# A change to a kernel

A Trainium2 kernel in raw Bass. Each change is traced through the code before it is run; then its result is given, and at the end why.

## The inputs

From the reference program:

~~~python
kernel_name = 'mk_flamingo_gated_d1_seqx_r8_9073a9'
~~~

The reference program's inputs, by name, type and shape:

~~~text
x: float32 [32, 64, 512]
ctx_4096: float32 [32, 64, 512]
g_xattn: float32 [1]
g_ffn: float32 [1]
L0_xattn_Wq: float32 [4096, 512]
L0_xattn_Wk: float32 [1024, 512]
L0_xattn_Wv: float32 [1024, 512]
L0_xattn_Wd: float32 [512, 4096]
L0_ffn_gate_w: float32 [1792, 512]
L0_ffn_gate_su: float32 [1792, 4]
L0_ffn_gate_sv: float32 [4, 512]
L0_ffn_up_w: float32 [1792, 512]
L0_ffn_up_su: float32 [1792, 4]
L0_ffn_up_sv: float32 [4, 512]
L0_ffn_down_w: float32 [512, 1792]
L0_ffn_down_su: float32 [512, 4]
L0_ffn_down_sv: float32 [4, 1792]
~~~

## The kernel

This version passes the check below. Parts that the changes do not touch are left out, as marked.

~~~python
from contextlib import ExitStack
import concourse.bass as bass
from concourse import mybir
F32 = mybir.dt.float32
F32R = mybir.dt.float32r
ALU = mybir.AluOpType
ACT = mybir.ActivationFunctionType
AX = mybir.AxisListType
ds = bass.ds
P = 128
B, S, D = 32, 64, 512
T = B * S
TT = T // P
KC = D // P
HKV, G, DK = 8, 4, 128
C = 256
NCH = T // C
CB = C // S
CT = C // P
NU = HKV * NCH
NORM = NU - NCH + 3
I = 1792
NJ = I // P
NP = 3 * NJ
FC = 512
NFC = T // FC
FT = FC // P
NIG = NJ // 2
R = 4
SCALE = float(DK) ** -0.5
MASKED = -3.0e38
EPS = 1e-5
def bass_flamingo_gated_block(nc, x, ctx_t, g_xattn, g_ffn, w1, wq, wd, wf, sf_l, sf_r, out):
    with ExitStack() as es:
        def sb(name, shape, dt=F32, stack=es):
            return stack.enter_context(nc.sbuf_tensor(name, shape, dt))
        def sem(name):
            return es.enter_context(nc.semaphore(name))
        kd = nc.dram_tensor("k_scratch", [HKV, NCH, P, C], F32).ap()
        vd = nc.dram_tensor("v_scratch", [HKV, NCH, P, CT, DK], F32).ap()
        ed = nc.dram_tensor("ffn_eff_scratch", [NP, P, D], F32).ap()
# ... lines 42 to 44 left out
        tg = sb("tg", [P, 2])
# ... lines 46 to 56 left out
        X = sb("X", [P, TT, D])
# ... lines 58 to 71 left out
        with ExitStack() as two:
            wq_hi = sb("wq_hi", [P, G, KC, DK], F32R, two)
            wq_lo = sb("wq_lo", [P, G, KC, DK], F32R, two)
            wq_raw = sb("wq_raw", [P, G, KC, DK], F32, two)
            k_sb = sb("k_sb", [P, C], F32, two)
            v_sb = sb("v_sb", [P, CT, DK], F32, two)
            q_sb = sb("q_sb", [P, CB, G, S], F32, two)
            prob = sb("prob", [P, CB * G // 2, S], F32, two)
            wd_hi = sb("wd_hi", [P, 2, G, D], F32R, two)
            wd_lo = sb("wd_lo", [P, 2, G, D], F32R, two)
            wd_raw = sb("wd_raw", [P, G, D], F32, two)
            e_raw = sb("e_raw", [P, D], F32, two)
            e_eff = sb("e_eff", [P, D], F32, two)
            e_l = sb("e_l", [R, 4, P], F32, two)
            e_r = sb("e_r", [R, 4, P], F32, two)
            pt_sb = sb("pt_sb", [P, CT, G * S], F32, two)
            o_hi = sb("o_hi", [P, G, C], F32R, two)
            o_lo = sb("o_lo", [P, G, C], F32R, two)
        with ExitStack() as three:
# ... lines 91 to 99 left out
            sb("over_wd_lo1", [P, G, D], F32, three)
            dn_hi = [sb(f"dn_hi{t}", [P, D], F32R, three) for t in range(2)]
            dn_lo = [sb(f"dn_lo{t}", [P, D], F32R, three) for t in range(2)]
            sb("over_ffn_pieces", [P, 9, D], F32, three)
            f_raw = [sb(f"f_raw{t}", [P, 3, D], F32, three) for t in range(2)]
        bank = [es.enter_context(nc.psum_tensor(f"bank{i}", [P, 512], F32)) for i in range(8)]
        d_x = sem("d_x")
        d_g = sem("d_g")
        d_w1 = [sem(f"d_w1_{n}") for n in range(8)]
        d_c = sem("d_c")
        d_ko = [sem(f"d_ko{n}") for n in range(4)]
        d_vo = [sem(f"d_vo{n}") for n in range(2)]
        d_k, d_v, d_wq, d_wd = sem("d_k"), sem("d_v"), sem("d_wq"), sem("d_wd")
        d_e, d_eo = sem("d_e"), sem("d_eo")
        d_f = [sem(f"d_f{t}") for t in range(2)]
        d_out = sem("d_out")
        g_const, g_pow, g_clo = sem("g_const"), sem("g_pow"), sem("g_clo")
# ... lines 117 to 123 left out
        p_q, p_s, p_pt, p_o, p_y, p_e = sem("p_q"), sem("p_s"), sem("p_pt"), sem("p_o"), sem("p_y"), sem("p_e")
        a_q, a_exp, a_pt, a_o, a_wq, a_wd = (sem("a_q"), sem("a_exp"), sem("a_pt"), sem("a_o"), sem("a_wq"),
                                             sem("a_wd"))
        v_add, v_max, v_sub, v_sum, v_inv, v_p = (sem("v_add"), sem("v_max"), sem("v_sub"), sem("v_sum"),
                                                  sem("v_inv"), sem("v_p"))
        v_o, v_y, v_e = sem("v_o"), sem("v_y"), sem("v_e")
        p_g, p_d = sem("p_g"), sem("p_d")
        a_s, a_d = sem("a_s"), sem("a_d")
        a_f = [sem(f"a_f{t}") for t in range(2)]
        v_m, v_d, v_yf = sem("v_m"), sem("v_d"), sem("v_yf")
        def f32(ap):
            return ap.bitcast(F32)
        def three_pass(eng, to, pairs):
            terms = [t for (ah, al), (bh, bl) in pairs for t in ((ah, bh), (ah, bl), (al, bh))]
            for n, (a, b) in enumerate(terms):
                last = eng.matmul(to, a, b, start=(n == 0), stop=(n == len(terms) - 1))
            return last
# ... lines 141 to 156 left out
        def ln_pow(g, m):
            g.wait_ge(v_eps, m + 1)
            g.tensor_tensor(rstd[:, :], veps[:, :], neg_half[:, :], ALU.pow).then_inc(g_pow, 1)
# ... lines 160 to 173 left out
        def ln_hi(a, tile, n, bk):
            a.wait_ge(p_xt, n + 1)
            a.activation(xt_hi[:, :, ds(tile * P, P)], bk[:, :].rearrange("p (k t) -> p k t", k=KC),
                         ACT.Copy).then_inc(a_xt, 1)
        def ln_lo(v, tile, n, bk):
            v.wait_ge(a_xt, n + 1)
            v.tensor_tensor(xt_lo[:, :, ds(tile * P, P)], bk[:, :].rearrange("p (k t) -> p k t", k=KC),
                            f32(xt_hi[:, :, ds(tile * P, P)]), ALU.subtract).then_inc(v_xt, 1)
        block = es.enter_context(nc.Block())
        @block.sync
        def _(sp):
            def load_c(c):
                sp.wait_ge(a_chi, c)
                sp.wait_ge(g_clo, c)
                sp.dma_start(c_raw[:, :, :], ctx_t[ds(c, 1)].rearrange("a p k t -> (a p) k t")).then_inc(d_c, 16)
            def store_kv(c):
                for n in range(4):
                    sp.wait_ge(a_k, 4 * c + n + 1)
                    sp.dma_start(kd.rearrange("h c p t -> c p h t")[ds(c, 1)].rearrange("a p h t -> (a p) h t")
                                 [:, 2 * n:2 * n + 2, :],
                                 k_st[:, 2 * n:2 * n + 2, :]).then_inc(d_ko[n], 16)
                for n in range(2):
                    sp.wait_ge(v_v, 4 * c + 2 * n + 2)
                    sp.dma_start(vd.rearrange("h c p t d -> c p h (t d)")[ds(c, 1)]
                                 .rearrange("a p h n -> (a p) h n")[:, 4 * n:4 * n + 4, :],
                                 v_st[:, n, :, :, :].rearrange("p h t d -> p h (t d)")).then_inc(d_vo[n], 16)
            def load_w1(n):
                sp.dma_start(w1_raw[:, 2 * n:2 * n + 2, :],
                             w1[2 * n:2 * n + 2].rearrange("n p d -> p n d")).then_inc(d_w1[n], 16)
# ... lines 203 to 205 left out
            load_c(1)
            for n in range(4, 8):
                load_w1(n)
            for n in range(4):
                sp.dma_start(X[:, 4 * n:4 * n + 4, :], x[4 * n:4 * n + 4].rearrange("n p d -> p n d")).then_inc(d_x, 16)
            sp.dma_start(graw[:, 0:1], g_xattn[None, :].to_broadcast([P, 1])).then_inc(d_g, 16)
            sp.dma_start(graw[:, 1:2], g_ffn[None, :].to_broadcast([P, 1])).then_inc(d_g, 16)
            with sp.Fori(0, NCH - 2) as c:
                load_c(c + 2)
                store_kv(c)
            store_kv(NCH - 2)
            def load_k(u):
                sp.dma_start(k_sb[:, :], kd.rearrange("h c p t -> (h c) p t")[ds(u, 1)]
                             .rearrange("a p t -> (a p) t")).then_inc(d_k, 16)
            def load_v(u):
                sp.dma_start(v_sb[:, :, :], vd.rearrange("h c p t d -> (h c) p t d")[ds(u, 1)]
                             .rearrange("a p t d -> (a p) t d")).then_inc(d_v, 16)
            def load_e(m):
                sp.dma_start(e_raw[:, :], wf[ds(m, 1)].rearrange("a p d -> (a p) d")).then_inc(d_e, 16)
                sp.dma_start(e_l[:, :, :], sf_l[ds(m, 1)].rearrange("a r s d -> (a r) s d")).then_inc(d_e, 16)
                sp.dma_start(e_r[:, :, :], sf_r[ds(m, 1)].rearrange("a r s d -> (a r) s d")).then_inc(d_e, 16)
            for n in range(4):
                sp.wait_ge(d_ko[n], 16 * (NCH - 1))
            for n in range(2):
                sp.wait_ge(d_vo[n], 16 * (NCH - 1))
            sp.wait_ge(p_k, 4 * NCH)
            load_k(0)
            load_v(0)
            store_kv(NCH - 1)
            sp.wait_ge(p_v, 4 * NCH)
            load_e(0)
            def unit_dmas(i, with_e, more_e):
                if with_e:
                    sp.wait_ge(v_e, i + 1)
                    sp.dma_start(ed[ds(i, 1)].rearrange("a p d -> (a p) d"), e_eff[:, :]).then_inc(d_eo, 16)
                    if more_e:
                        load_e(i + 1)
                sp.wait_ge(p_o, 2 * i)
                sp.dma_start(v_sb[:, :, :], vd.rearrange("h c p t d -> (h c) p t d")[ds(i, 1)]
                             .rearrange("a p t d -> (a p) t d")).then_inc(d_v, 16)
                sp.wait_ge(p_s, i + 1)
                load_k(i + 1)
            sp.wait_ge(v_e, 1)
            sp.dma_start(ed[0], e_eff[:, :]).then_inc(d_eo, 16)
            load_e(1)
            for n in range(4):
                sp.wait_ge(d_ko[n], 16 * NCH)
            for n in range(2):
                sp.wait_ge(d_vo[n], 16 * NCH)
            sp.wait_ge(p_s, 1)
            load_k(1)
            with sp.Fori(1, NP - 1) as i:
                unit_dmas(i, True, True)
            unit_dmas(NP - 1, True, False)
            def load_f(ig, t):
                sp.dma_start(f_raw[t][:, :, :], ed.rearrange("(j n) p d -> j p n d", n=3)[ds(2 * ig + t, 1)]
                             .rearrange("a p n d -> (a p) n d")).then_inc(d_f[t], 16)
            sp.wait_ge(d_eo, 16 * NP)
            for t in range(2):
                load_f(0, t)
            with sp.Fori(NP, NU - 1) as i:
                unit_dmas(i, False, False)
            sp.wait_ge(p_o, 2 * (NU - 1))
            load_v(NU - 1)
            with sp.Fori(1, NIG) as ig:
                for t in range(2):
                    sp.wait_ge(g_f[t], 3 * ig)
                    load_f(ig, t)
            with sp.Fori(0, NFC) as c:
                sp.wait_ge(v_yf, FT * ((NIG - 1) * NFC + c + 1))
                sp.dma_start(out[ds(FT * c, FT)].rearrange("n p d -> p n d"),
                             X[:, ds(FT * c, FT), :]).then_inc(d_out, 16)
            sp.wait_ge(d_out, 16 * NFC)
        @block.tensor
        def _(pe):
            pe.wait_ge(g_const, 6)
# ... lines 282 to 305 left out
            def transposes(m):
                for p in range(2):
                    ln_transpose(pe, 2 * m + p, p, bank[4 + p], 2)
# ... lines 309 to 321 left out
            def queries(u):
# ... lines 323 to 326 left out
                for e in range(G):
# ... lines 328 to 333 left out
                    if e % 2:
                        last.then_inc(p_q, 1)
            def effective(m):
                pe.wait_ge(d_e, 48 * (m + 1))
                if not (isinstance(m, int) and m == 0):
                    pe.wait_ge(v_e, m)
                for s in range(4):
                    last = pe.matmul(bank[3][:, s * P:(s + 1) * P], e_l[:, s, :], e_r[:, s, :], start=True, stop=True)
                last.then_inc(p_e, 1)
            def prob_transposes(u):
                pe.wait_ge(v_p, u + 1)
                for s in range(4):
                    last = pe.transpose(bank[2][:, s * P:(s + 1) * P],
                                        prob[:, 2 * s:2 * s + 2, :].rearrange("p b k -> p (b k)"), ident[:, :])
                last.then_inc(p_pt, 1)
            def output(u, t):
                if t == 0:
# ... lines 351 to 354 left out
                if not (isinstance(u, int) and u == 0):
                    pe.wait_ge(v_y, 2 * u + t - 1)
                three_pass(pe, bank[6 + t][:, :],
                           [((o_hi[:, e, t * P:(t + 1) * P], o_lo[:, e, t * P:(t + 1) * P]),
                             (wd_hi[:, ds(par, 1), e, :].rearrange("p a d -> p (a d)"),
                              wd_lo[:, ds(par, 1), e, :].rearrange("p a d -> p (a d)"))) for e in range(G)]
                           ).then_inc(p_y, 1)
            def weighted_values(u):
                pe.wait_ge(a_pt, u + 1)
                pe.wait_ge(d_v, 16 * (u + 1))
                if not (isinstance(u, int) and u == 0):
                    pe.wait_ge(v_o, 2 * u)
                for b in range(2):
                    for t in range(CT):
                        last = pe.matmul(bank[4 + b][:, t * 256:(t + 1) * 256], v_sb[b * S:(b + 1) * S, t, :],
                                         pt_sb[b * S:(b + 1) * S, t, :], start=True, stop=True)
                    last.then_inc(p_o, 1)
            def scores(u):
                pe.wait_ge(a_q, 2 * u + 2)
                pe.wait_ge(d_k, 16 * (u + 1))
                if not (isinstance(u, int) and u == 0):
                    pe.wait_ge(a_pt, u)
                for t in range(CT):
                    for e in range(2):
                        for b in range(2):
                            n = (t * 2 + e) * 2 + b
                            cb = 2 * t + b
                            last = pe.matmul(bank[2][:, n * S:(n + 1) * S],
                                             q_sb[:, cb, 2 * e:2 * e + 2, :].rearrange("p e s -> p (e s)"),
                                             k_sb[:, cb * S:(cb + 1) * S], start=True, stop=True)
                last.then_inc(p_s, 1)
            def step(i, with_e=False, norm_of=None):
                if not (isinstance(i, int) and i >= NU):
                    queries(i)
                if with_e:
                    effective(i)
                if norm_of is not None:
                    ln_transpose(pe, 2 * norm_of + TT, 0, bank[3], 1)
                output(i - 2, 0)
                if not (isinstance(i, int) and i > NU):
                    prob_transposes(i - 1)
                output(i - 2, 1)
                if norm_of is not None:
                    ln_transpose(pe, 2 * norm_of + TT + 1, 1, bank[3], 1)
                if not (isinstance(i, int) and i > NU):
                    weighted_values(i - 1)
                if not (isinstance(i, int) and i >= NU):
                    scores(i)
# ... lines 403 to 425 left out
            def gate_up(ig, c, t):
                u = NFC * ig + c
                if isinstance(ig, int) and ig == 0:
                    pe.wait_ge(a_xt, TT + FT * (c + 1))
                    pe.wait_ge(v_xt, TT + FT * (c + 1))
                pe.wait_ge(g_f[t], 3 * ig + 2)
                if not (isinstance(u, int) and u == 0):
                    pe.wait_ge(v_m, 2 * u + t - 1)
                at = ds(c * FC, FC)
                for n in range(2):
                    last = three_pass(pe, bank[2 * t + n][:, :],
                                      [((gu_hi[t][:, n, k, :], gu_lo[t][:, n, k, :]), (xt_hi[:, k, at], xt_lo[:, k, at]))
                                       for k in range(KC)])
                last.then_inc(p_g, 1)
            def down(ig, c, t):
# ... lines 441 to 443 left out
                for n in range(FT):
                    if t == 0 and not (isinstance(u, int) and u == 0):
                        pe.wait_ge(v_yf, FT * (u - 1) + n + 1)
                    for q, (a, w) in enumerate(((d_hi, dn_hi), (d_hi, dn_lo), (d_lo, dn_hi))):
                        last = pe.matmul(bank[4 + n][:, :], a[t][:, n * P:(n + 1) * P], w[t][:, :],
                                         start=(t == 0 and q == 0), stop=(t == 1 and q == 2))
                last.then_inc(p_d, 1)
            pe.wait_ge(a_q, 2 * NU)
            pe.wait_ge(a_pt, NU)
            gate_up(0, 0, 0)
            pe.wait_ge(v_o, 2 * NU)
            transposes(TT - 1)
            pe.wait_ge(v_y, 2 * NU)
            gate_up(0, 0, 1)
            pe.wait_ge(v_xt, 2 * TT)
            down(0, 0, 0)
            with pe.Fori(1, NFC) as c:
# ... lines 461 to 476 left out
        def _(a):
# ... lines 478 to 500 left out
            def norm_hi(m):
                for p in range(2):
                    ln_hi(a, 2 * m + p, 2 * m + p, bank[4 + p])
# ... lines 504 to 515 left out
            def split_queries(h):
                a.wait_ge(d_wq, 16 * (h + 1))
                if not (isinstance(h, int) and h == 0):
                    a.wait_ge(p_q, 2 * NCH * h)
                for e in range(G):
                    a.activation(wq_hi[:, e, :, :].rearrange("p k d -> p (k d)"),
                                 wq_raw[:, e, :, :].rearrange("p k d -> p (k d)"), ACT.Copy).then_inc(a_wq, 1)
# ... lines 523 to 527 left out
            def split_weights(h):
                split_queries(h)
                split_output(h)
            def queries_out(u):
                if not (isinstance(u, int) and u == 0):
                    a.wait_ge(p_s, u)
                for n in range(2):
                    a.wait_ge(p_q, 2 * u + n + 1)
                    a.activation(q_sb[:, :, 2 * n:2 * n + 2, :].rearrange("p b e s -> p e b s"),
                                 bank[n][:, :].rearrange("p (e b s) -> p e b s", e=2, b=CB),
                                 ACT.Copy).then_inc(a_q, 1)
            def exponentials(u):
                a.wait_ge(v_sub, u + 1)
                a.activation(prob[:, :, :], prob[:, :, :], ACT.Exp, scale=SCALE).then_inc(a_exp, 1)
            def probs_out(u):
                a.wait_ge(p_pt, u + 1)
                if not (isinstance(u, int) and u == 0):
                    a.wait_ge(p_o, 2 * u)
                a.activation(pt_sb[:, :, :].rearrange("p t k -> p (t k)"), bank[2][:, :], ACT.Copy).then_inc(a_pt, 1)
            def out_hi(u):
                if not (isinstance(u, int) and u == 0):
                    a.wait_ge(p_y, 2 * u)
                for b in range(2):
                    a.wait_ge(p_o, 2 * u + b + 1)
                    a.activation(o_hi[:, :, :].rearrange("p e (t b s) -> p b t e s", t=CT, b=2)[:, b],
                                 bank[4 + b][:, :].rearrange("p (t e s) -> p t e s", t=CT, e=G),
                                 ACT.Copy).then_inc(a_o, 1)
            def split_gu(ig, t):
                a.wait_ge(d_f[t], 16 * (ig + 1))
                if not (isinstance(ig, int) and ig == 0):
                    a.wait_ge(p_g, 2 * NFC * ig - 1 + t)
                for n in range(2):
                    a.activation(gu_hi[t][:, n, :, :].rearrange("p k d -> p (k d)"), f_raw[t][:, n, :],
                                 ACT.Copy).then_inc(a_f[t], 1)
            def split_dn(ig, t):
                if not (isinstance(ig, int) and ig == 0):
                    a.wait_ge(p_d, 2 * NFC * ig - 1 + t)
                a.activation(dn_hi[t][:, :], f_raw[t][:, 2, :], ACT.Copy).then_inc(a_f[t], 1)
            a.wait_ge(p_k, 4 * NCH)
            split_queries(0)
# ... lines 568 to 574 left out
                a.wait_ge(d_ko[n], 16 * NCH)
            for n in range(2):
                a.wait_ge(d_vo[n], 16 * NCH)
            def step(q, norm_of=None, norm_before=True):
                if not (isinstance(q, int) and q > NU + 1):
                    probs_out(q - 2)
                if norm_of is not None and norm_before:
                    ln_hi(a, 2 * norm_of - 1, 2 * norm_of - 1 + TT, bank[3])
                if not (isinstance(q, int) and q > NU + 1):
                    out_hi(q - 2)
                if not (isinstance(q, int) and q > NU):
                    exponentials(q - 1)
                if not (isinstance(q, int) and q >= NU):
                    queries_out(q)
                if norm_of is not None:
                    ln_hi(a, 2 * norm_of, 2 * norm_of + TT, bank[3])
# ... lines 591 to 611 left out
            def silu_and_hi(u, t):
                a.wait_ge(p_g, 2 * u + t + 1)
                if not (isinstance(u, int) and u == 0):
                    a.wait_ge(v_m, 2 * u + t - 1)
                a.activation(s_sb[t][:, :], bank[2 * t][:, :], ACT.Silu).then_inc(a_s, 1)
                a.wait_ge(v_m, 2 * u + t + 1)
                if not (isinstance(u, int) and u == 0):
                    a.wait_ge(p_d, 2 * u + t - 1)
                a.activation(d_hi[t][:, :], d_sb[t][:, :], ACT.Copy).then_inc(a_d, 1)
            def group(ig, first, last):
                for c in (0, None, NFC - 1):
                    if c is None:
                        with a.Fori(1, NFC - 1) as c:
                            for t in range(2):
                                silu_and_hi(NFC * ig + c, t)
                        continue
                    for t in range(2):
                        silu_and_hi(NFC * ig + c, t)
                        if c == 0 and t == 0 and first:
                            norm_hi_last()
                        if c == 0 and not first:
                            split_dn(ig, t)
                        if c == NFC - 1 and not last:
                            split_gu(ig + 1, t)
            def norm_hi_last():
                for p in range(2):
                    ln_hi(a, TT - 2 + p, 2 * TT - 2 + p, bank[4 + p])
# ... lines 639 to 643 left out
        def _(v):
# ... lines 645 to 659 left out
            def values_out(c, first):
                for n in range(4):
                    half, t = n // 2, n % 2
                    v.wait_ge(p_v, 4 * c + n + 1)
                    if not first:
                        v.wait_ge(d_vo[half], 16 * c)
                    v.tensor_copy(v_st[:, half, :, t, :], bank[2 + t][:, :].rearrange("p (h d) -> p h d", h=4))\
                     .then_inc(v_v, 1)
            def norm(tile, m):
                ln_stats(v, tile, m)
                ln_apply(v, tile, m)
            def norm_lo(m):
                for p in range(2):
                    ln_lo(v, 2 * m + p, 2 * m + p, bank[4 + p])
            values_out(0, True)
            v.wait_ge(d_x, 64)
            norm(0, 0)
            values_out(1, False)
            with v.Fori(2, NCH) as c:
                norm_lo(c - 2)
                values_out(c, False)
# ... lines 681 to 684 left out
            def masked_minus_max(u):
                v.wait_ge(p_s, u + 1)
                if not (isinstance(u, int) and u == 0):
                    v.wait_ge(p_pt, u)
                v.tensor_tensor(prob[:, :, :], bank[2][:, :].rearrange("p (n k) -> p n k", k=S),
                                mask[:, :].rearrange("p (o k) -> p o k", o=1).broadcast_to(rows),
                                ALU.add).then_inc(v_add, 1)
                v.wait_ge(v_add, u + 1)
                v.tensor_reduce(row_max[:, :], prob[:, :, :], AX.X, ALU.max).then_inc(v_max, 1)
                v.wait_ge(v_max, u + 1)
                v.tensor_tensor(prob[:, :, :], prob[:, :, :],
                                row_max[:, :].rearrange("p (n o) -> p n o", o=1).broadcast_to(rows),
                                ALU.subtract).then_inc(v_sub, 1)
            def normalised(u):
                v.wait_ge(a_exp, u + 1)
                v.tensor_reduce(row_sum[:, :], prob[:, :, :], AX.X, ALU.add).then_inc(v_sum, 1)
                v.wait_ge(v_sum, u + 1)
                v.reciprocal(row_inv[:, :], row_sum[:, :]).then_inc(v_inv, 1)
                v.wait_ge(v_inv, u + 1)
                v.tensor_tensor(prob[:, :, :], prob[:, :, :],
                                row_inv[:, :].rearrange("p (n o) -> p n o", o=1).broadcast_to(rows),
                                ALU.mult).then_inc(v_p, 1)
            def effective(m):
                v.wait_ge(p_e, m + 1)
                if not (isinstance(m, int) and m == 0):
                    v.wait_ge(d_eo, 16 * m)
                v.tensor_tensor(e_eff[:, :], bank[3][:, :], e_raw[:, :], ALU.mult).then_inc(v_e, 1)
            def out_lo(u):
                if not (isinstance(u, int) and u == 0):
                    v.wait_ge(p_y, 2 * u)
                for b in range(2):
                    v.wait_ge(a_o, 2 * u + b + 1)
                    part = [o[:, :, :].rearrange("p e (t b s) -> p b t e s", t=CT, b=2)[:, b] for o in (o_lo, o_hi)]
                    v.tensor_tensor(part[0], bank[4 + b][:, :].rearrange("p (t e s) -> p t e s", t=CT, e=G),
                                    f32(part[1]), ALU.subtract).then_inc(v_o, 1)
            def add_to_x(u):
                for t in range(CT):
                    v.wait_ge(p_y, 2 * u + t + 1)
                    at = X[:, ds(CT * (u % NCH) + t, 1), :].rearrange("p a d -> p (a d)")
                    v.scalar_tensor_tensor(at, bank[6 + t][:, :], tg[:, 0:1], at, ALU.mult, ALU.add).then_inc(v_y, 1)
            def step(i, with_e=False, norm_of=None, pair=None):
                if not (isinstance(i, int) and i > NU):
                    masked_minus_max(i - 1)
                    normalised(i - 1)
                if with_e:
                    effective(i)
                if norm_of is not None:
                    ln_lo(v, 2 * norm_of, 2 * norm_of + TT, bank[3])
                add_to_x(i - 2)
                if norm_of is not None:
                    ln_lo(v, 2 * norm_of + 1, 2 * norm_of + 1 + TT, bank[3])
                if not (isinstance(i, int) and i > NU):
                    out_lo(i - 1)
                if pair is not None:
                    v.wait_ge(v_y, 2 * (i - 1))
                    norm(2 * pair, pair + NCH)
            v.wait_ge(a_tanh, 1)
            effective(0)
            masked_minus_max(0)
            norm_lo(NCH - 1)
            normalised(0)
            effective(1)
            out_lo(0)
            with v.Fori(2, NP) as i:
                step(i, True)
            with v.Fori(NP, NORM - 1) as i:
                step(i)
            step(NORM - 1, pair=0)
# ... lines 753 to 756 left out
            def product(u, t):
                first = isinstance(u, int) and u == 0
                v.wait_ge(a_s, 2 * u + t + 1)
                if not first:
                    v.wait_ge(v_d, 2 * u + t - 1)
                v.tensor_tensor(d_sb[t][:, :], bank[2 * t + 1][:, :], s_sb[t][:, :], ALU.mult).then_inc(v_m, 1)
                v.wait_ge(a_d, 2 * u + t + 1)
                if not first:
                    v.wait_ge(p_d, 2 * u + t - 1)
                v.tensor_tensor(d_lo[t][:, :], d_sb[t][:, :], f32(d_hi[t][:, :]), ALU.subtract).then_inc(v_d, 1)
            def add_ffn(u):
                v.wait_ge(p_d, 2 * u + 2)
                for n in range(FT):
                    at = X[:, ds(FT * (u % NFC) + n, 1), :].rearrange("p a d -> p (a d)")
                    v.scalar_tensor_tensor(at, bank[4 + n][:, :], tg[:, 1:2], at, ALU.mult, ALU.add).then_inc(v_yf, 1)
            product(0, 0)
            for p in range(2):
# ... lines 774 to 790 left out
            def clo(c, p):
                g.wait_ge(a_chi, c + 1)
                g.tensor_tensor(c_lo[p][:, :, :], c_raw[:, :, :], f32(c_hi[p][:, :, :]), ALU.subtract).then_inc(g_clo, 1)
# ... lines 794 to 803 left out
            def load_queries(h):
                g.dma_start(wq_raw[:, :, :, :].rearrange("p e k d -> p (e k d)"),
                            wq[ds(h, 1)].rearrange("a p n -> (a p) n")).then_inc(d_wq, 16)
            def load_output(h):
                g.dma_start(wd_raw[:, :, :].rearrange("p e d -> p (e d)"),
                            wd[ds(h, 1)].rearrange("a p n -> (a p) n")).then_inc(d_wd, 16)
# ... lines 810 to 852 left out
def kernel(**inputs):
# ... lines 854 to 863 left out
    up = [K4(a[f"L0_ffn_{n}_w"].T).reshape(KC, P, NJ, P).transpose(2, 1, 0, 3).reshape(NJ, P, D) for n in ("gate", "up")]
    down = a["L0_ffn_down_w"].T.reshape(NJ, P, D)
    wf = np.stack([*up, down], 1).reshape(NP, P, D)
    left = [np.broadcast_to(a[f"L0_ffn_{n}_sv"].reshape(1, R, KC, P), (NJ, R, KC, P)) for n in ("gate", "up")]
    right = [np.broadcast_to(a[f"L0_ffn_{n}_su"].T.reshape(R, NJ, 1, P).transpose(1, 0, 2, 3), (NJ, R, KC, P))
             for n in ("gate", "up")]
    left.append(np.broadcast_to(a["L0_ffn_down_sv"].reshape(R, NJ, 1, P).transpose(1, 0, 2, 3), (NJ, R, KC, P)))
    right.append(np.broadcast_to(a["L0_ffn_down_su"].T.reshape(1, R, KC, P), (NJ, R, KC, P)))
    arrays = {
        "x": a["x"].reshape(TT, P, D), "ctx_t": ctx, "g_xattn": a["g_xattn"], "g_ffn": a["g_ffn"],
        "w1": np.concatenate([wk, wv]), "wq": wq, "wd": wd, "wf": wf,
        "sf_l": np.stack(left, 1).reshape(NP, R, KC, P), "sf_r": np.stack(right, 1).reshape(NP, R, KC, P),
    }
    arrays = {k: np.ascontiguousarray(v) for k, v in arrays.items()}
    nc = bacc.Bacc("TRN2", target_bir_lowering=False, num_devices=1)
    args = [nc.dram_tensor(f"in_{k}", v.shape, F32, kind="ExternalInput").ap() for k, v in arrays.items()]
    out = nc.dram_tensor("out", [TT, P, D], F32, kind="ExternalOutput").ap()
# ... lines 881 to 884 left out
~~~

## The check

Each version is built for the chip and then run in the instruction-level simulator with its race detector on. The run must end, and the outputs must be finite and agree with the reference within bounds. A version can fail by a data race, a semaphore race, a deadlock, NaN or inf, wrong values, a read of memory that it has not written, or a refusal by the build. The simulator fills memory that was never written with NaN and refuses most reads of bytes that still belong to an earlier tile.

## Change 1, to the kernel above

~~~diff
--- before.py
+++ after.py
@@ -74,7 +74,7 @@
             wq_lo = sb("wq_lo", [P, G, KC, DK], F32R, two)
             wq_raw = sb("wq_raw", [P, G, KC, DK], F32, two)
             k_sb = sb("k_sb", [P, C], F32, two)
-            v_sb = sb("v_sb", [P, CT, DK], F32, two)
+            v_raw = sb("v_raw", [P, CT, DK], F32, two)
             q_sb = sb("q_sb", [P, CB, G, S], F32, two)
             prob = sb("prob", [P, CB * G // 2, S], F32, two)
             wd_hi = sb("wd_hi", [P, 2, G, D], F32R, two)
@@ -82,9 +82,14 @@
             wd_raw = sb("wd_raw", [P, G, D], F32, two)
             e_raw = sb("e_raw", [P, D], F32, two)
             e_eff = sb("e_eff", [P, D], F32, two)
-            e_l = sb("e_l", [R, 4, P], F32, two)
-            e_r = sb("e_r", [R, 4, P], F32, two)
-            pt_sb = sb("pt_sb", [P, CT, G * S], F32, two)
+            el_raw = sb("el_raw", [P, P], F32, two)
+            er_raw = sb("er_raw", [P, D], F32, two)
+            el = sb("el", [P, P], F32R, two)
+            er = sb("er", [P, D], F32R, two)
+            pt_hi = sb("pt_hi", [P, CT, G * S], F32R, two)
+            pt_lo = sb("pt_lo", [P, CT, G * S], F32R, two)
+            v_hi = sb("v_hi", [P, CT, DK], F32R, two)
+            v_lo = sb("v_lo", [P, CT, DK], F32R, two)
             o_hi = sb("o_hi", [P, G, C], F32R, two)
             o_lo = sb("o_lo", [P, G, C], F32R, two)
         with ExitStack() as three:
@@ -100,8 +105,9 @@
             sb("over_wd_lo1", [P, G, D], F32, three)
             dn_hi = [sb(f"dn_hi{t}", [P, D], F32R, three) for t in range(2)]
             dn_lo = [sb(f"dn_lo{t}", [P, D], F32R, three) for t in range(2)]
-            sb("over_ffn_pieces", [P, 9, D], F32, three)
-            f_raw = [sb(f"f_raw{t}", [P, 3, D], F32, three) for t in range(2)]
+            f_raw = [sb(f"f_raw{t}", [P, 3, D], F32, three) for t in range(1)]
+            sb("over_attention_2", [P, 34, P], F32, three)
+            f_raw.append(sb("f_raw1", [P, 3, D], F32, three))
         bank = [es.enter_context(nc.psum_tensor(f"bank{i}", [P, 512], F32)) for i in range(8)]
         d_x = sem("d_x")
         d_g = sem("d_g")
@@ -110,7 +116,7 @@
         d_ko = [sem(f"d_ko{n}") for n in range(4)]
         d_vo = [sem(f"d_vo{n}") for n in range(2)]
         d_k, d_v, d_wq, d_wd = sem("d_k"), sem("d_v"), sem("d_wq"), sem("d_wd")
-        d_e, d_eo = sem("d_e"), sem("d_eo")
+        d_e, d_eo, d_lr = sem("d_e"), sem("d_eo"), sem("d_lr")
         d_f = [sem(f"d_f{t}") for t in range(2)]
         d_out = sem("d_out")
         g_const, g_pow, g_clo = sem("g_const"), sem("g_pow"), sem("g_clo")
@@ -126,11 +132,14 @@
                                              sem("a_wd"))
         v_add, v_max, v_sub, v_sum, v_inv, v_p = (sem("v_add"), sem("v_max"), sem("v_sub"), sem("v_sum"),
                                                   sem("v_inv"), sem("v_p"))
-        v_o, v_y, v_e = sem("v_o"), sem("v_y"), sem("v_e")
-        p_g, p_d = sem("p_g"), sem("p_d")
+        v_o, v_y, v_e, v_lr = sem("v_o"), sem("v_y"), sem("v_e"), sem("v_lr")
+        a_v, v_vl, v_pt = sem("a_v"), sem("v_vl"), sem("v_pt")
+        p_g, p_d, p_yf = sem("p_g"), sem("p_d"), sem("p_yf")
         a_s, a_d = sem("a_s"), sem("a_d")
         a_f = [sem(f"a_f{t}") for t in range(2)]
         v_m, v_d, v_yf = sem("v_m"), sem("v_d"), sem("v_yf")
+        def d_used(eng, u, t):
+            eng.wait_ge(p_d if t == 0 else p_yf, u if t == 0 else FT * u)
         def f32(ap):
             return ap.bitcast(F32)
         def three_pass(eng, to, pairs):
@@ -186,12 +195,13 @@
                 sp.wait_ge(a_chi, c)
                 sp.wait_ge(g_clo, c)
                 sp.dma_start(c_raw[:, :, :], ctx_t[ds(c, 1)].rearrange("a p k t -> (a p) k t")).then_inc(d_c, 16)
-            def store_kv(c):
+            def store_k(c):
                 for n in range(4):
                     sp.wait_ge(a_k, 4 * c + n + 1)
                     sp.dma_start(kd.rearrange("h c p t -> c p h t")[ds(c, 1)].rearrange("a p h t -> (a p) h t")
                                  [:, 2 * n:2 * n + 2, :],
                                  k_st[:, 2 * n:2 * n + 2, :]).then_inc(d_ko[n], 16)
+            def store_v(c):
                 for n in range(2):
                     sp.wait_ge(v_v, 4 * c + 2 * n + 2)
                     sp.dma_start(vd.rearrange("h c p t d -> c p h (t d)")[ds(c, 1)]
@@ -206,24 +216,30 @@
             load_c(1)
             for n in range(4, 8):
                 load_w1(n)
+            load_c(2)
+            store_k(0)
             for n in range(4):
                 sp.dma_start(X[:, 4 * n:4 * n + 4, :], x[4 * n:4 * n + 4].rearrange("n p d -> p n d")).then_inc(d_x, 16)
             sp.dma_start(graw[:, 0:1], g_xattn[None, :].to_broadcast([P, 1])).then_inc(d_g, 16)
             sp.dma_start(graw[:, 1:2], g_ffn[None, :].to_broadcast([P, 1])).then_inc(d_g, 16)
-            with sp.Fori(0, NCH - 2) as c:
+            store_v(0)
+            with sp.Fori(1, NCH - 2) as c:
                 load_c(c + 2)
-                store_kv(c)
-            store_kv(NCH - 2)
+                store_k(c)
+                store_v(c)
+            store_k(NCH - 2)
+            store_v(NCH - 2)
             def load_k(u):
                 sp.dma_start(k_sb[:, :], kd.rearrange("h c p t -> (h c) p t")[ds(u, 1)]
                              .rearrange("a p t -> (a p) t")).then_inc(d_k, 16)
             def load_v(u):
-                sp.dma_start(v_sb[:, :, :], vd.rearrange("h c p t d -> (h c) p t d")[ds(u, 1)]
+                sp.dma_start(v_raw[:, :, :], vd.rearrange("h c p t d -> (h c) p t d")[ds(u, 1)]
                              .rearrange("a p t d -> (a p) t d")).then_inc(d_v, 16)
             def load_e(m):
                 sp.dma_start(e_raw[:, :], wf[ds(m, 1)].rearrange("a p d -> (a p) d")).then_inc(d_e, 16)
-                sp.dma_start(e_l[:, :, :], sf_l[ds(m, 1)].rearrange("a r s d -> (a r) s d")).then_inc(d_e, 16)
-                sp.dma_start(e_r[:, :, :], sf_r[ds(m, 1)].rearrange("a r s d -> (a r) s d")).then_inc(d_e, 16)
+            def load_lr(m):
+                sp.dma_start(el_raw[:, :], sf_l[ds(m, 1)].rearrange("a p d -> (a p) d")).then_inc(d_lr, 16)
+                sp.dma_start(er_raw[:, :], sf_r[ds(m, 1)].rearrange("a p d -> (a p) d")).then_inc(d_lr, 16)
             for n in range(4):
                 sp.wait_ge(d_ko[n], 16 * (NCH - 1))
             for n in range(2):
@@ -231,30 +247,29 @@
             sp.wait_ge(p_k, 4 * NCH)
             load_k(0)
             load_v(0)
-            store_kv(NCH - 1)
+            store_k(NCH - 1)
+            store_v(NCH - 1)
             sp.wait_ge(p_v, 4 * NCH)
+            load_lr(0)
             load_e(0)
-            def unit_dmas(i, with_e, more_e):
-                if with_e:
+            def unit_dmas(i, e_now, e_next):
+                if e_next:
+                    sp.wait_ge(v_lr, 5 * i + 5)
+                    load_lr(i + 1)
+                if e_now:
                     sp.wait_ge(v_e, i + 1)
                     sp.dma_start(ed[ds(i, 1)].rearrange("a p d -> (a p) d"), e_eff[:, :]).then_inc(d_eo, 16)
-                    if more_e:
-                        load_e(i + 1)
-                sp.wait_ge(p_o, 2 * i)
-                sp.dma_start(v_sb[:, :, :], vd.rearrange("h c p t d -> (h c) p t d")[ds(i, 1)]
-                             .rearrange("a p t d -> (a p) t d")).then_inc(d_v, 16)
+                if e_next:
+                    load_e(i + 1)
+                sp.wait_ge(v_vl, i + 1)
+                load_v(i + 1)
                 sp.wait_ge(p_s, i + 1)
                 load_k(i + 1)
-            sp.wait_ge(v_e, 1)
-            sp.dma_start(ed[0], e_eff[:, :]).then_inc(d_eo, 16)
-            load_e(1)
             for n in range(4):
                 sp.wait_ge(d_ko[n], 16 * NCH)
             for n in range(2):
                 sp.wait_ge(d_vo[n], 16 * NCH)
-            sp.wait_ge(p_s, 1)
-            load_k(1)
-            with sp.Fori(1, NP - 1) as i:
+            with sp.Fori(0, NP - 1) as i:
                 unit_dmas(i, True, True)
             unit_dmas(NP - 1, True, False)
             def load_f(ig, t):
@@ -265,17 +280,18 @@
                 load_f(0, t)
             with sp.Fori(NP, NU - 1) as i:
                 unit_dmas(i, False, False)
-            sp.wait_ge(p_o, 2 * (NU - 1))
-            load_v(NU - 1)
             with sp.Fori(1, NIG) as ig:
                 for t in range(2):
                     sp.wait_ge(g_f[t], 3 * ig)
                     load_f(ig, t)
-            with sp.Fori(0, NFC) as c:
+            with sp.Fori(0, NFC - 1) as c:
                 sp.wait_ge(v_yf, FT * ((NIG - 1) * NFC + c + 1))
                 sp.dma_start(out[ds(FT * c, FT)].rearrange("n p d -> p n d"),
                              X[:, ds(FT * c, FT), :]).then_inc(d_out, 16)
-            sp.wait_ge(d_out, 16 * NFC)
+            for n in range(TT - FT, TT):
+                sp.wait_ge(v_yf, FT * (NIG - 1) * NFC + n + 1)
+                sp.dma_start(out[n], X[:, n, :]).then_inc(d_out, 16)
+            sp.wait_ge(d_out, 16 * (NFC - 1 + FT))
         @block.tensor
         def _(pe):
             pe.wait_ge(g_const, 6)
@@ -334,12 +350,10 @@
                     if e % 2:
                         last.then_inc(p_q, 1)
             def effective(m):
-                pe.wait_ge(d_e, 48 * (m + 1))
+                pe.wait_ge(v_lr, 5 * m + 5)
                 if not (isinstance(m, int) and m == 0):
                     pe.wait_ge(v_e, m)
-                for s in range(4):
-                    last = pe.matmul(bank[3][:, s * P:(s + 1) * P], e_l[:, s, :], e_r[:, s, :], start=True, stop=True)
-                last.then_inc(p_e, 1)
+                pe.matmul(bank[3][:, :], el[:, :], er[:, :], start=True, stop=True).then_inc(p_e, 1)
             def prob_transposes(u):
                 pe.wait_ge(v_p, u + 1)
                 for s in range(4):
@@ -361,19 +375,21 @@
                            ).then_inc(p_y, 1)
             def weighted_values(u):
                 pe.wait_ge(a_pt, u + 1)
-                pe.wait_ge(d_v, 16 * (u + 1))
+                pe.wait_ge(v_pt, u + 1)
+                pe.wait_ge(v_vl, u + 1)
                 if not (isinstance(u, int) and u == 0):
                     pe.wait_ge(v_o, 2 * u)
-                for b in range(2):
-                    for t in range(CT):
-                        last = pe.matmul(bank[4 + b][:, t * 256:(t + 1) * 256], v_sb[b * S:(b + 1) * S, t, :],
-                                         pt_sb[b * S:(b + 1) * S, t, :], start=True, stop=True)
-                    last.then_inc(p_o, 1)
+                for t in range(CT):
+                    for q, (vv, pp) in enumerate(((v_hi, pt_hi), (v_hi, pt_lo), (v_lo, pt_hi))):
+                        for b in range(2):
+                            last = pe.matmul(bank[4 + b][:, t * 256:(t + 1) * 256], vv[b * S:(b + 1) * S, t, :],
+                                             pp[b * S:(b + 1) * S, t, :], start=(q == 0), stop=(q == 2))
+                last.then_inc(p_o, 1)
             def scores(u):
                 pe.wait_ge(a_q, 2 * u + 2)
                 pe.wait_ge(d_k, 16 * (u + 1))
                 if not (isinstance(u, int) and u == 0):
-                    pe.wait_ge(a_pt, u)
+                    pe.wait_ge(v_pt, u)
                 for t in range(CT):
                     for e in range(2):
                         for b in range(2):
@@ -447,9 +463,12 @@
                     for q, (a, w) in enumerate(((d_hi, dn_hi), (d_hi, dn_lo), (d_lo, dn_hi))):
                         last = pe.matmul(bank[4 + n][:, :], a[t][:, n * P:(n + 1) * P], w[t][:, :],
                                          start=(t == 0 and q == 0), stop=(t == 1 and q == 2))
-                last.then_inc(p_d, 1)
+                    if t == 1:
+                        last.then_inc(p_yf, 1)
+                if t == 0:
+                    last.then_inc(p_d, 1)
             pe.wait_ge(a_q, 2 * NU)
-            pe.wait_ge(a_pt, NU)
+            pe.wait_ge(v_pt, NU)
             gate_up(0, 0, 0)
             pe.wait_ge(v_o, 2 * NU)
             transposes(TT - 1)
@@ -539,16 +558,21 @@
             def exponentials(u):
                 a.wait_ge(v_sub, u + 1)
                 a.activation(prob[:, :, :], prob[:, :, :], ACT.Exp, scale=SCALE).then_inc(a_exp, 1)
-            def probs_out(u):
+            def probs_hi(u):
                 a.wait_ge(p_pt, u + 1)
                 if not (isinstance(u, int) and u == 0):
-                    a.wait_ge(p_o, 2 * u)
-                a.activation(pt_sb[:, :, :].rearrange("p t k -> p (t k)"), bank[2][:, :], ACT.Copy).then_inc(a_pt, 1)
+                    a.wait_ge(p_o, u)
+                a.activation(pt_hi[:, :, :].rearrange("p t k -> p (t k)"), bank[2][:, :], ACT.Copy).then_inc(a_pt, 1)
+            def values_hi(u):
+                a.wait_ge(d_v, 16 * (u + 1))
+                if not (isinstance(u, int) and u == 0):
+                    a.wait_ge(p_o, u)
+                a.activation(v_hi[:, :, :], v_raw[:, :, :], ACT.Copy).then_inc(a_v, 1)
             def out_hi(u):
                 if not (isinstance(u, int) and u == 0):
                     a.wait_ge(p_y, 2 * u)
+                a.wait_ge(p_o, u + 1)
                 for b in range(2):
-                    a.wait_ge(p_o, 2 * u + b + 1)
                     a.activation(o_hi[:, :, :].rearrange("p e (t b s) -> p b t e s", t=CT, b=2)[:, b],
                                  bank[4 + b][:, :].rearrange("p (t e s) -> p t e s", t=CT, e=G),
                                  ACT.Copy).then_inc(a_o, 1)
@@ -561,7 +585,7 @@
                                  ACT.Copy).then_inc(a_f[t], 1)
             def split_dn(ig, t):
                 if not (isinstance(ig, int) and ig == 0):
-                    a.wait_ge(p_d, 2 * NFC * ig - 1 + t)
+                    d_used(a, NFC * ig, t)
                 a.activation(dn_hi[t][:, :], f_raw[t][:, 2, :], ACT.Copy).then_inc(a_f[t], 1)
             a.wait_ge(p_k, 4 * NCH)
             split_queries(0)
@@ -575,14 +599,16 @@
                 a.wait_ge(d_ko[n], 16 * NCH)
             for n in range(2):
                 a.wait_ge(d_vo[n], 16 * NCH)
+            values_hi(0)
             def step(q, norm_of=None, norm_before=True):
                 if not (isinstance(q, int) and q > NU + 1):
-                    probs_out(q - 2)
+                    probs_hi(q - 2)
                 if norm_of is not None and norm_before:
                     ln_hi(a, 2 * norm_of - 1, 2 * norm_of - 1 + TT, bank[3])
                 if not (isinstance(q, int) and q > NU + 1):
                     out_hi(q - 2)
                 if not (isinstance(q, int) and q > NU):
+                    values_hi(q - 1)
                     exponentials(q - 1)
                 if not (isinstance(q, int) and q >= NU):
                     queries_out(q)
@@ -616,7 +642,7 @@
                 a.activation(s_sb[t][:, :], bank[2 * t][:, :], ACT.Silu).then_inc(a_s, 1)
                 a.wait_ge(v_m, 2 * u + t + 1)
                 if not (isinstance(u, int) and u == 0):
-                    a.wait_ge(p_d, 2 * u + t - 1)
+                    d_used(a, u, t)
                 a.activation(d_hi[t][:, :], d_sb[t][:, :], ACT.Copy).then_inc(a_d, 1)
             def group(ig, first, last):
                 for c in (0, None, NFC - 1):
@@ -672,9 +698,9 @@
                 for p in range(2):
                     ln_lo(v, 2 * m + p, 2 * m + p, bank[4 + p])
             values_out(0, True)
+            values_out(1, False)
             v.wait_ge(d_x, 64)
             norm(0, 0)
-            values_out(1, False)
             with v.Fori(2, NCH) as c:
                 norm_lo(c - 2)
                 values_out(c, False)
@@ -709,6 +735,27 @@
                 if not (isinstance(m, int) and m == 0):
                     v.wait_ge(d_eo, 16 * m)
                 v.tensor_tensor(e_eff[:, :], bank[3][:, :], e_raw[:, :], ALU.mult).then_inc(v_e, 1)
+            def split_lr(m):
+                v.wait_ge(d_lr, 32 * (m + 1))
+                if not (isinstance(m, int) and m == 0):
+                    v.wait_ge(p_e, m)
+                v.tensor_copy(el[:, :], el_raw[:, :]).then_inc(v_lr, 1)
+                v.tensor_copy(er[:, :], er_raw[:, :]).then_inc(v_lr, 1)
+                v.wait_ge(v_lr, 5 * m + 2)
+                for to, raw, at in ((el, el_raw, slice(64, 128)), (er, er_raw, slice(32, 64)),
+                                    (er, er_raw, slice(96, 128))):
+                    v.tensor_tensor(to[at, :], raw[at, :], f32(to[at, :]), ALU.subtract).then_inc(v_lr, 1)
+            def probs_lo(u):
+                v.wait_ge(a_pt, u + 1)
+                if not (isinstance(u, int) and u == 0):
+                    v.wait_ge(p_o, u)
+                v.tensor_tensor(pt_lo[:, :, :].rearrange("p t k -> p (t k)"), bank[2][:, :],
+                                f32(pt_hi[:, :, :]).rearrange("p t k -> p (t k)"), ALU.subtract).then_inc(v_pt, 1)
+            def values_lo(u):
+                v.wait_ge(a_v, u + 1)
+                if not (isinstance(u, int) and u == 0):
+                    v.wait_ge(p_o, u)
+                v.tensor_tensor(v_lo[:, :, :], v_raw[:, :, :], f32(v_hi[:, :, :]), ALU.subtract).then_inc(v_vl, 1)
             def out_lo(u):
                 if not (isinstance(u, int) and u == 0):
                     v.wait_ge(p_y, 2 * u)
@@ -717,12 +764,11 @@
                     part = [o[:, :, :].rearrange("p e (t b s) -> p b t e s", t=CT, b=2)[:, b] for o in (o_lo, o_hi)]
                     v.tensor_tensor(part[0], bank[4 + b][:, :].rearrange("p (t e s) -> p t e s", t=CT, e=G),
                                     f32(part[1]), ALU.subtract).then_inc(v_o, 1)
-            def add_to_x(u):
-                for t in range(CT):
-                    v.wait_ge(p_y, 2 * u + t + 1)
-                    at = X[:, ds(CT * (u % NCH) + t, 1), :].rearrange("p a d -> p (a d)")
-                    v.scalar_tensor_tensor(at, bank[6 + t][:, :], tg[:, 0:1], at, ALU.mult, ALU.add).then_inc(v_y, 1)
-            def step(i, with_e=False, norm_of=None, pair=None):
+            def add_to_x(u, t):
+                v.wait_ge(p_y, 2 * u + t + 1)
+                at = X[:, ds(CT * (u % NCH) + t, 1), :].rearrange("p a d -> p (a d)")
+                v.scalar_tensor_tensor(at, bank[6 + t][:, :], tg[:, 0:1], at, ALU.mult, ALU.add).then_inc(v_y, 1)
+            def step(i, with_e=False, e_next=False, norm_of=None, pair=None):
                 if not (isinstance(i, int) and i > NU):
                     masked_minus_max(i - 1)
                     normalised(i - 1)
@@ -730,23 +776,37 @@
                     effective(i)
                 if norm_of is not None:
                     ln_lo(v, 2 * norm_of, 2 * norm_of + TT, bank[3])
-                add_to_x(i - 2)
+                add_to_x(i - 2, 0)
+                if not (isinstance(i, int) and i > NU):
+                    probs_lo(i - 1)
+                add_to_x(i - 2, 1)
                 if norm_of is not None:
                     ln_lo(v, 2 * norm_of + 1, 2 * norm_of + 1 + TT, bank[3])
                 if not (isinstance(i, int) and i > NU):
                     out_lo(i - 1)
+                if not (isinstance(i, int) and i >= NU):
+                    values_lo(i)
+                if e_next:
+                    split_lr(i + 1)
                 if pair is not None:
                     v.wait_ge(v_y, 2 * (i - 1))
                     norm(2 * pair, pair + NCH)
             v.wait_ge(a_tanh, 1)
+            split_lr(0)
             effective(0)
+            split_lr(1)
             masked_minus_max(0)
             norm_lo(NCH - 1)
             normalised(0)
             effective(1)
+            values_lo(0)
+            probs_lo(0)
             out_lo(0)
-            with v.Fori(2, NP) as i:
-                step(i, True)
+            values_lo(1)
+            split_lr(2)
+            with v.Fori(2, NP - 1) as i:
+                step(i, True, True)
+            step(NP - 1, True)
             with v.Fori(NP, NORM - 1) as i:
                 step(i)
             step(NORM - 1, pair=0)
@@ -762,11 +822,11 @@
                 v.tensor_tensor(d_sb[t][:, :], bank[2 * t + 1][:, :], s_sb[t][:, :], ALU.mult).then_inc(v_m, 1)
                 v.wait_ge(a_d, 2 * u + t + 1)
                 if not first:
-                    v.wait_ge(p_d, 2 * u + t - 1)
+                    d_used(v, u, t)
                 v.tensor_tensor(d_lo[t][:, :], d_sb[t][:, :], f32(d_hi[t][:, :]), ALU.subtract).then_inc(v_d, 1)
             def add_ffn(u):
-                v.wait_ge(p_d, 2 * u + 2)
                 for n in range(FT):
+                    v.wait_ge(p_yf, FT * u + n + 1)
                     at = X[:, ds(FT * (u % NFC) + n, 1), :].rearrange("p a d -> p (a d)")
                     v.scalar_tensor_tensor(at, bank[4 + n][:, :], tg[:, 1:2], at, ALU.mult, ALU.add).then_inc(v_yf, 1)
             product(0, 0)
@@ -864,15 +924,20 @@
     up = [K4(a[f"L0_ffn_{n}_w"].T).reshape(KC, P, NJ, P).transpose(2, 1, 0, 3).reshape(NJ, P, D) for n in ("gate", "up")]
     down = a["L0_ffn_down_w"].T.reshape(NJ, P, D)
     wf = np.stack([*up, down], 1).reshape(NP, P, D)
-    left = [np.broadcast_to(a[f"L0_ffn_{n}_sv"].reshape(1, R, KC, P), (NJ, R, KC, P)) for n in ("gate", "up")]
-    right = [np.broadcast_to(a[f"L0_ffn_{n}_su"].T.reshape(R, NJ, 1, P).transpose(1, 0, 2, 3), (NJ, R, KC, P))
-             for n in ("gate", "up")]
-    left.append(np.broadcast_to(a["L0_ffn_down_sv"].reshape(R, NJ, 1, P).transpose(1, 0, 2, 3), (NJ, R, KC, P)))
-    right.append(np.broadcast_to(a["L0_ffn_down_su"].T.reshape(1, R, KC, P), (NJ, R, KC, P)))
+    su, sv = ({n: a[f"L0_ffn_{n}_{x}"] for n in ("gate", "up", "down")} for x in ("su", "sv"))
+    left, right = np.zeros((NJ, 3, 4, 32, P), np.float32), np.zeros((NJ, 3, 4, 32, KC, P), np.float32)
+    for n, name in enumerate(("gate", "up", "down")):
+        for s in range(KC):
+            rows = slice(R * s, R * s + R)
+            at_j = (su if name != "down" else {"down": sv["down"].T})[name].T.reshape(R, NJ, P).transpose(1, 0, 2)
+            at_s = (sv[name] if name != "down" else su["down"].T).reshape(R, KC, P)[:, s]
+            l, r = (at_s[None], at_j) if name != "down" else (at_j, at_s[None])
+            left[:, n, :, rows] = l[:, None]
+            right[:, n, :, rows, s] = r[:, None]
     arrays = {
         "x": a["x"].reshape(TT, P, D), "ctx_t": ctx, "g_xattn": a["g_xattn"], "g_ffn": a["g_ffn"],
         "w1": np.concatenate([wk, wv]), "wq": wq, "wd": wd, "wf": wf,
-        "sf_l": np.stack(left, 1).reshape(NP, R, KC, P), "sf_r": np.stack(right, 1).reshape(NP, R, KC, P),
+        "sf_l": left.reshape(NP, P, P), "sf_r": right.reshape(NP, P, D),
     }
     arrays = {k: np.ascontiguousarray(v) for k, v in arrays.items()}
     nc = bacc.Bacc("TRN2", target_bir_lowering=False, num_devices=1)
~~~

### Trace

1. The diff in order, without judgement.
- `two`: `v_sb` becomes `v_raw`; `e_l`, `e_r`, `pt_sb` give way to `el_raw`, `er_raw`, `el`, `er`, `pt_hi`, `pt_lo`, `v_hi`, `v_lo`.
- `three`: `f_raw0` moves before a 34-piece pad and `f_raw1` after it.
- Semaphores `d_lr`, `v_lr`, `a_v`, `v_vl`, `v_pt`, `p_yf` are added, with the helper `d_used`.
- Sync: `store_kv` is split; `load_e` keeps one DMA on `d_e` and `load_lr` makes two on `d_lr`; `unit_dmas` is reordered; the last output chunk leaves by tile.
- Tensor: `effective` becomes one matmul into `bank[3]`, with a new wait; `weighted_values` makes three passes into banks 4 and 5; `scores` waits on `v_pt`; `down` counts `p_yf` when t is 1.
- Scalar: `probs_hi`, `values_hi`, and `out_hi` with a new `p_o` count.
- Vector: `split_lr`, `probs_lo`, `values_lo`, `add_to_x(u, t)`, per-bank `add_ffn`.
- Host: `sf_l` is [NP, P, P] and `sf_r` is [NP, P, D].

2. Does the overlay put `f_raw0` on live bytes? In `two` the names up to `wd_raw` take 73728 bytes per partition, unchanged. `e_raw` and `e_eff` reach 77824, `el_raw` 78336, `er_raw` 80384, `el` 80896, `er` 82944, the pt pair 87040, the v pair 89088, the o pair 97280. The old end was 92160, which is 73728 plus the 9 old pieces of 2048. By that alignment `f_raw0` is at 73728 to 79872, the pad of 17408 ends at 97280, and `f_raw1` ends at 103424, below the old 104448. So `f_raw0` covers `e_raw`, `e_eff`, `el_raw` and part of `er_raw`. `sp.wait_ge(d_eo, 16 * NP)` with NP = 42 follows the last `v_e`; that follows `p_e` 42, which follows `v_lr` 210, the last reads of the raw factors. That line closes it. Lines 91 to 99 are left out, so the alignment is inferred from the sums.

3. Are the host factors right? Rows R*s to R*s+3 of each 32-row group hold factor chunk s, nonzero in `right` only in column block s. `right[:, n, :, rows, s]` uses integers and slices only, giving (NJ, 4, R, P), and `r[:, None]` broadcasts to it. The four groups become hi·hi, hi·lo, lo·hi and lo·lo, because `el` is replaced by its residue in rows 64:128 and `er` in 32:64 and 96:128. The sum is the old product in `bank[3]`, 512 columns, one bank. The starts 32, 64 and 96 put both SBUF inputs in one quadrant. Values agree.

4. Is `weighted_values` legal in PSUM? For bank 4 the order is t=0 q=0,1,2, then t=1 q=0,1,2. Each group ends before the next start clears the bank's bits, so no partial sum is lost. Row tile b=0 writes only bank 4 and b=1 only bank 5. The Trainium skill's PSUM page warns of different row tiles meeting in one bank; `bank[4 + b]` keeps them apart.

5. Do Scalar and Vector meet in `bank[2]`? `probs_lo(u)` has `v.wait_ge(a_pt, u + 1)`, so it follows the activation's completion. `scores(u)` then waits for `v_pt` u. Trip u=1: `scores(1)` needs `v_pt` 1, from `probs_lo(0)`. Closed.

6. Can the new waits deadlock? Middle trip i=10. Vector `probs_lo(9)` needs `probs_hi(9)`, Scalar step 11, which needs `p_pt` 10 from Tensor step 10, after `output(8, 0)`. That output needs `add_to_x(7, 0)`, long past. `weighted_values(9)` needs `v_vl` 10, from Vector step 9. `values_lo(10)` needs `values_hi(10)`, Scalar step 11, after `p_o` 10 and `d_v` 176; `load_v(10)` is in `unit_dmas(9)` after `v_vl` 10. `split_lr(11)` needs `d_lr` 384, from `unit_dmas(10)`, which starts after `p_s` 10 and needs `v_lr` 55 from Vector step 9. No cycle. On the last trip, `unit_dmas(62)` loads unit 63 for k and v, the final unit.

7. What orders the load of `e_raw`? Before, `pe.wait_ge(d_e, 48 * (m + 1))` covered three DMAs, `e_raw` among them, and Vector inherited that through `p_e`. The change replaces it with `pe.wait_ge(v_lr, 5 * m + 5)`. `v_lr` comes from `split_lr`, whose DMA wait is `v.wait_ge(d_lr, 32 * (m + 1))`, counting only `el_raw` and `er_raw`. `e_raw` still increments `d_e`.
Does Vector wait on `d_e` itself? Its `effective(m)` waits on `p_e` m+1 and, for m above 0, `d_eo` 16m, then runs `v.tensor_tensor(e_eff[:, :], bank[3][:, :], e_raw[:, :], ALU.mult)`. No printed line now waits on `d_e`.

8. Trips by hand. m=0: Sync issues `load_lr(0)` and then `load_e(0)`. Vector passes at `d_lr` 32, splits, Tensor raises `p_e` to 1, Vector reads `e_raw`; `d_e` may still be 0. m=1: `unit_dmas(0)` issues `load_lr(1)`, the store of `ed[0]`, then `load_e(1)`. `effective(1)` needs `d_lr` 64, `p_e` 2 and `d_eo` 16. The store precedes `load_e(1)` on the queue, so `d_eo` 16 says nothing of that load. m=41: `load_e(41)` in `unit_dmas(40)` follows the store of 40; `d_eo` 656 again says nothing of that load.
Could queue order serve, since `load_lr(0)` is issued before `load_e(0)`? That is the earlier DMA finishing, not the later one, and the Trainium skill's DMA page states that DMAs on one queue are not ordered and that only the full completion count shows landing. The read is unordered with the DMA write on every trip.
Could a left-out line wait on `d_e`? Such a line is unchanged, and none appears inside the printed `effective` or between its printed calls for m=0 and m=1.

9. Remaining places. `d_used` at t=0 asks `p_d` u, one per unit; at t=1 `p_yf` 4u, four per unit; both match `down`. `add_ffn` waits `p_yf` 4u+n+1, bank by bank. The final `d_out` count is 16*(3+4), three chunks and four tiles. `out_hi` waits `p_o` u+1, after both banks are complete. The interior of `queries` and `output` is partly left out, so their waits are not judged.

10. Weighing. Layout, factors, PSUM groups and the wait cycle hold. The single fault is the lost wait on `d_e`: Vector reads `e_raw` while its load may be in flight, certain as an unordered pair at m=0 and each later m. On the first trip the bytes may well have arrived in time, so unwritten memory or wrong values are only possible, whereas the race detector sees the missing order even then. The forecast is a data race on `e_raw`.

Verdict before the run: it fails with a data race (chance of passing: 4 in 100).

### Result

The version failed with a data race.

~~~text
RaceCondition: Single-core race (core 0)
READ(e_raw) without proper synchronization with prior op WRITE(e_raw) that updates d_e to 16, but this READ only waited on d_e >= 0. The prior op is SDMA packets on HWDGE queue of SP (qSPDynamicHW) engines 0,1,2,3,4,5,6,7,8,9,10,11,12,13,14,15 (#74 on engine 0).
Prior Instruction I-175 :  SP DMACopy out=[dt.float32@e_raw_set:[[512, 128], [1, 512]]] in=[dt.float32@in_wf_set:[[512, 128], [1, 512]]] queue=qSPDynamicHW mode=Copy oob_is_err=True cce_op=AluOpType.bypass single_packet=False ant_dge_precooked=True  update:S[d_e]+=16
Current Instruction I-3897 : DVE TensorTensor wait:S[p_e]>=1 out=[dt.float32@e_eff_set:[[512, 128], [1, 512]]] in=[dt.float32@bank3_set:[[512, 128], [1, 512]], dt.float32@e_raw_set:[[512, 128], [1, 512]]] op=AluOpType.mult  update:S[v_e]++1
~~~

## Trying a fix

Step 7 found this fault. The READ of `e_raw` is Vector's `effective(0)`: the `wait:S[p_e]>=1` is its count for m=0. The unpaired WRITE is the `in_wf` copy in `load_e(0)`, raising `d_e` to 16. A repair can give that sole reader a wait for 16 * (m + 1).

~~~diff
--- before.py
+++ after.py
@@ -733,4 +733,5 @@
             def effective(m):
                 v.wait_ge(p_e, m + 1)
+                v.wait_ge(d_e, 16 * (m + 1))
                 if not (isinstance(m, int) and m == 0):
                     v.wait_ge(d_eo, 16 * m)
~~~

Each load adds 16 to `d_e`, and `load_e(m + 1)` is issued only after `v_e` reaches m + 1, so the count covers exactly loads 0 to m. `load_e(m)` needs only earlier results, `v_lr` 5m and `v_e` m among them, so no cycle appears. `load_f`, which covers `e_raw`, follows `d_eo` and hence these reads. The risk left is a later fault in left-out lines, such as a `p_d` count on GPSIMD; passing is likely. Chance of passing: 86 in 100.

The patched version passed the check.

The run confirms that the count on `d_e` orders the read of `e_raw`, and that no second fault lay behind it in the check; the patched version was not run on a chip. The patch cures the fault and keeps all of the change: the wait stands at the one printed reader, and `load_lr` keeps its own semaphore. The forecast's `p_d` count on GPSIMD was a guess at left-out lines, and no such fault appeared.

## Why change 1 failed

The rule that decides it is in the Trainium skill's DMA page: only the full count of a DMA's completion semaphore shows that its data has landed, and the counts of DMAs issued earlier on the same queue do not show it. Within one ring a later packet's write does come after an earlier packet's read, but that does not order the landing of `load_e` before Vector's read. Before the change `pe.wait_ge(d_e, 48 * (m + 1))` gave that count for all three loads, and Vector inherited it through `p_e`. On a chip `e_eff` can come out wrong too, since nothing holds the read back until the bytes arrive; no chip run is shown.

The trace in hindsight. The forecast was right, by the reported cause. Step 7 decided it by following `d_e` to its lost wait; step 8 added that queue order and `d_eo` do not replace it. Both steps hold.

Step 2 inferred the alignment of the overlay from sums, as lines there are left out; step 9 left `queries` and `output` unjudged for the same reason. The message settles that no left-out line orders this read. The pass of the patched version agrees with steps 2 to 6 and 9 on layout, factors, PSUM groups and waits, in the simulator only.

To carry over. When a DMA group that shared one semaphore is split over two and a consumer's wait moves to the new one, list every buffer the old wait covered, also for engines that inherited it through another semaphore, and find the wait, direct or inherited, that now covers each buffer.
